# Retuning how many message rows the sync engine fetches per slot, and the spacing of the groups it serves

A Trainium2 kernel in raw Bass, reviewed for correctness before it was run.

## The reference

~~~python
import numpy as np
import jax
import jax.numpy as jnp
def _softmax(x, axis=-1):
    return jax.nn.softmax(x, axis=axis)
def _gelu(x):
    return jax.nn.gelu(x, approximate=True)
def _silu(x):
    return jax.nn.silu(x)
def _sigmoid(x):
    return jax.nn.sigmoid(x)
def _layernorm(x, axis=-1, eps=1e-05):
    m = jnp.mean(x, axis=axis, keepdims=True)
    v = jnp.var(x, axis=axis, keepdims=True)
    return (x - m) / jnp.sqrt(v + eps)
def _scatter_add(tgt, idx, src, axis=0):
    return tgt.at[idx].add(src)
def _segment_sum(src, seg, n):
    return jax.ops.segment_sum(src, seg, n)
kernel_name = 'mk_gnn_resnorm_d2_gnn_r32_619fd0'
def setup_inputs(seed: int=0):
    np.random.seed(seed)
    _w = jnp.asarray
    def _rec_inputs():
        import jax
        import jax.numpy as jnp
        _gk = jax.random.key(seed)
        x = -0.000202 + 1 * jax.random.normal(jax.random.fold_in(_gk, 1), (3125, 128), jnp.float32)
        src = jax.random.randint(jax.random.fold_in(_gk, 2), (100000,), 0, 3125, jnp.int32)
        dst = jax.random.randint(jax.random.fold_in(_gk, 3), (100000,), 0, 3125, jnp.int32)
        _o = jnp.argsort(dst, stable=True)
        src = src[_o]
        dst = dst[_o]
        edge_weight = jax.random.uniform(jax.random.fold_in(_gk, 13), (100000,), jnp.float32, 0.0, 1)
        return (x, src, dst, edge_weight)
    x, src, dst, edge_weight = _rec_inputs()
    def _L0_gnn_setup():
        import jax, jax.numpy as jnp
        import numpy as np
        N_NODES = 50000
        N_EDGES = 25000
        HID = 128
        key = jax.random.key(seed)
        ks = jax.random.split(key, 10)
        s_msg = 1.0 / np.sqrt(2 * HID + 1)
        s_u1 = 1.0 / np.sqrt(2 * HID)
        s_u2 = 1.0 / np.sqrt(HID)
        return {'z': jax.random.normal(ks[0], (N_NODES, HID), dtype=jnp.float32), 'edge_weight': jax.random.uniform(ks[1], (N_EDGES,), dtype=jnp.float32), 'edge_src': jax.random.randint(ks[2], (N_EDGES,), 0, N_NODES), 'edge_dst': jax.random.randint(ks[3], (N_EDGES,), 0, N_NODES), 'Wm': jax.random.normal(ks[4], (2 * HID + 1, HID), dtype=jnp.float32) * s_msg, 'bm': jax.random.normal(ks[5], (HID,), dtype=jnp.float32) * s_msg, 'W1': jax.random.normal(ks[6], (2 * HID, HID), dtype=jnp.float32) * s_u1, 'b1': jax.random.normal(ks[7], (HID,), dtype=jnp.float32) * s_u1, 'W2': jax.random.normal(ks[8], (HID, HID), dtype=jnp.float32) * s_u2, 'b2': jax.random.normal(ks[9], (HID,), dtype=jnp.float32) * s_u2}
    _L0_gnn_all = _L0_gnn_setup()
    _L0_gnn_in = {k: v for k, v in _L0_gnn_all.items() if k in ('Wm', 'bm', 'W1', 'b1', 'W2', 'b2')}
    del _L0_gnn_all
    def _L1_gnn_setup():
        import jax, jax.numpy as jnp
        import numpy as np
        N_NODES = 50000
        N_EDGES = 25000
        IN_CH, HID_CH, OUT_CH = (128, 256, 128)
        def _glorot(key, shape):
            fan_in, fan_out = (shape[1], shape[0])
            lim = float(np.sqrt(6.0 / (fan_in + fan_out)))
            return jax.random.uniform(key, shape, jnp.float32, -lim, lim)
        def _sage_conv(x, src, dst, Wl, bl, Wr, n_nodes):
            msg = x[src]
            agg = jax.ops.segment_sum(msg, dst, num_segments=n_nodes)
            deg = jax.ops.segment_sum(jnp.ones((src.shape[0],), x.dtype), dst, num_segments=n_nodes)
            mean = agg / jnp.maximum(deg, 1.0)[:, None]
            return mean @ Wl.T + bl + x @ Wr.T
        key = jax.random.key(seed)
        ks = jax.random.split(key, 8)
        x = jax.random.normal(ks[0], (N_NODES, IN_CH), jnp.float32)
        edge_index = jax.random.randint(ks[1], (2, N_EDGES), 0, N_NODES, jnp.int64)
        return {'x': x, 'edge_index': edge_index, 'W1l': _glorot(ks[2], (HID_CH, IN_CH)), 'b1l': jnp.zeros((HID_CH,), jnp.float32), 'W1r': _glorot(ks[3], (HID_CH, IN_CH)), 'W2l': _glorot(ks[4], (OUT_CH, HID_CH)), 'b2l': jnp.zeros((OUT_CH,), jnp.float32), 'W2r': _glorot(ks[5], (OUT_CH, HID_CH))}
    _L1_gnn_all = _L1_gnn_setup()
    _L1_gnn_in = {k: v for k, v in _L1_gnn_all.items() if k in ('W1l', 'b1l', 'W1r', 'W2l', 'b2l', 'W2r')}
    del _L1_gnn_all
    return {'x': x, 'src': src, 'dst': dst, 'edge_weight': edge_weight, 'L0_gnn_Wm': _L0_gnn_in['Wm'], 'L0_gnn_bm': _L0_gnn_in['bm'], 'L0_gnn_W1': _L0_gnn_in['W1'], 'L0_gnn_b1': _L0_gnn_in['b1'], 'L0_gnn_W2': _L0_gnn_in['W2'], 'L0_gnn_b2': _L0_gnn_in['b2'], 'L1_gnn_W1l': _L1_gnn_in['W1l'], 'L1_gnn_b1l': _L1_gnn_in['b1l'], 'L1_gnn_W1r': _L1_gnn_in['W1r'], 'L1_gnn_W2l': _L1_gnn_in['W2l'], 'L1_gnn_b2l': _L1_gnn_in['b2l'], 'L1_gnn_W2r': _L1_gnn_in['W2r']}
def reference(x, src, dst, edge_weight, L0_gnn_Wm, L0_gnn_bm, L0_gnn_W1, L0_gnn_b1, L0_gnn_W2, L0_gnn_b2, L1_gnn_W1l, L1_gnn_b1l, L1_gnn_W1r, L1_gnn_W2l, L1_gnn_b2l, L1_gnn_W2r):
    import jax
    import jax.numpy as jnp
    def _L0_gnn_ref(z, edge_weight, edge_src, edge_dst, Wm, bm, W1, b1, W2, b2):
        import jax, jax.numpy as jnp
        import numpy as np
        N_NODES = 50000
        N_EDGES = 25000
        HID = 128
        n, H = z.shape
        Wd, Ws, ww = (Wm[:H], Wm[H:2 * H], Wm[2 * H])
        msgs = z[edge_dst] @ Wd + z[edge_src] @ Ws + edge_weight[:, None] * ww[None, :] + bm
        agg = jax.ops.segment_max(msgs, edge_dst, num_segments=n)
        deg = jax.ops.segment_sum(jnp.ones_like(edge_weight), edge_dst, num_segments=n)
        agg = jnp.where(deg[:, None] > 0, agg, jnp.zeros((), dtype=z.dtype))
        W1a, W1b = (W1[:H], W1[H:])
        hidden = jax.nn.relu(z @ W1a + agg @ W1b + b1)
        return hidden @ W2 + b2
    def _L1_gnn_ref(x, edge_index, W1l, b1l, W1r, W2l, b2l, W2r):
        import jax, jax.numpy as jnp
        import numpy as np
        N_NODES = 50000
        N_EDGES = 25000
        IN_CH, HID_CH, OUT_CH = (128, 256, 128)
        def _glorot(key, shape):
            fan_in, fan_out = (shape[1], shape[0])
            lim = float(np.sqrt(6.0 / (fan_in + fan_out)))
            return jax.random.uniform(key, shape, jnp.float32, -lim, lim)
        def _sage_conv(x, src, dst, Wl, bl, Wr, n_nodes):
            msg = x[src]
            agg = jax.ops.segment_sum(msg, dst, num_segments=n_nodes)
            deg = jax.ops.segment_sum(jnp.ones((src.shape[0],), x.dtype), dst, num_segments=n_nodes)
            mean = agg / jnp.maximum(deg, 1.0)[:, None]
            return mean @ Wl.T + bl + x @ Wr.T
        src, dst = (edge_index[0], edge_index[1])
        n = x.shape[0]
        h = _sage_conv(x, src, dst, W1l, b1l, W1r, n)
        h = jax.nn.relu(h)
        out = _sage_conv(h, src, dst, W2l, b2l, W2r, n)
        return out
    edge_index = jnp.stack([src, dst])
    x = _layernorm(x + _L0_gnn_ref(x, edge_weight, src, dst, L0_gnn_Wm, L0_gnn_bm, L0_gnn_W1, L0_gnn_b1, L0_gnn_W2, L0_gnn_b2), axis=-1)
    x = _layernorm(x + _L1_gnn_ref(x, edge_index, L1_gnn_W1l, L1_gnn_b1l, L1_gnn_W1r, L1_gnn_W2l, L1_gnn_b2l, L1_gnn_W2r), axis=-1)
    return x
_drawn_inputs = setup_inputs
def setup_inputs(seed=0):
    import zlib
    import numpy as np
    out = dict(_drawn_inputs(seed))
    spreads = {'L1_gnn_b1l': (0.0, 0.1), 'L1_gnn_b2l': (0.0, 0.1)}
    factors = {'edge_weight': 8.0}
    for name, (base, spread) in spreads.items():
        noise = np.random.default_rng([zlib.crc32(name.encode()), seed]).standard_normal(out[name].shape)
        drawn = base * np.exp(spread * noise) if base else spread * noise
        out[name] = jnp.asarray(drawn.astype(out[name].dtype))
    for name, factor in factors.items():
        out[name] = (out[name] * factor).astype(out[name].dtype)
    return out
~~~

## The kernel before

This version passed the check below.

Parts that the change does not touch are left out, as marked.

~~~python
import concourse.bass as bass
from concourse import mybir
from contextlib import ExitStack
P = 128
N = 3125
F = 128
HID2 = 256
E = 100000
NT = -(-N // P)
LASTN = N - (NT - 1) * P
SB = 256
NS = -(-E // SB)
LASTE = E - (NS - 1) * SB
NG = -(-NS // 2)
BB = -(-NS // P)
BLAST = NS - (BB - 1) * P
EW = 2 * NG * SB
W = 13
COLS = NT * W
AW = N + W
AWORDS = NT * AW // 2
HR = 4
GR = 4
RAW = 5
EARLY = 2
MR = 2
WR = 2
RC = 16
XG = 4
NX = -(-NT // XG)
NODST = 4095
BIG = 1.7e38
EPS = 1e-5
SLACK = 32
NBL = -(-N // 512)
LATE = NT - 3
ROWS = 4
STEP = -(-P // ROWS)
OWN = tuple(range(STEP + 6, NG - 2, STEP))
MERGED = 22 * P
ORDER = (5, 0, 1, 2, 3, 4, 6)
NODES = "a source node, which is below N"
STARTS = "a superbatch's first destination node, which is below N"
def size(t):
    return LASTN if t == NT - 1 else P
def last_group(t):
    return min(NG - 1, 8 * t + 9)
def turn(t):
    return NG + 2 if t == NT - 1 else last_group(t)
def span(j):
    return (512 * j, 512 * j + 512) if j < 5 else (2560, MERGED) if j == 5 else (MERGED, N)
def plan():
    made = []
    for p in range(5):
        s = 32 * p + 38
        for q in range(p):
            made.append((s, p, 4 * q, 4 * q + 4, True))
            s += 2
        s = max(s, 32 * p + 49)
        for j in range(p + 1):
            made.append((s, j, 4 * p, 4 * p + 4, j == 0))
            s += 2
    for n, q in enumerate((4, 0, 1, 2, 3)):
        made.append((s + n, 5, 4 * q, 4 * q + 4, n > 0))
    for j in range(6):
        made.append((NG - 3 + j, j, 20, LATE, j == 0))
    return made
PIECES = plan()
LOADS = [c for c, p in enumerate(PIECES) if p[4]]
DRAIN = ((NG + 3, 0, 6), (NG + 4, 6, 10), (NG + 6, 10, 14), (NG + 8, 14, 18), (NG + 11, 18, LATE))
def landings(g):
    return sum(4 - (i in OWN) for i in range(g % GR, g + 1, GR))
def supers(g):
    return range(2 * g, min(2 * g + 2, NS))
def edges(g):
    return len(supers(g)) * SB
def gnn_kernel(nc, x, src, dst, w, Wm, bm, W1, b1, W2, b2, W1lT, b1l, W1rT, W2lT, b2l, W2rT, out):
    f32, i32, bf16, f16 = mybir.dt.float32, mybir.dt.int32, mybir.dt.bfloat16, mybir.dt.float16
    ALU, ACT = mybir.AluOpType, mybir.ActivationFunctionType
    def dram(name, shape, dt=f32):
        return nc.dram_tensor(name, shape, dt, kind="Internal").ap()
    zs_d = dram("zs_d", [NT * P, F])
    x1_d = dram("x1_d", [NT * P, F])
    r_d = dram("r_d", [NT * P, F])
    g_d = dram("g_d", [NT * P, F])
    parts_d = dram("parts_d", [NT * P, 3 * F], bf16)
    zr_d = dram("zr_d", [2 * P, NT * P])
    scale_d = dram("scale_d", [1, NT * P])
    mask_d = dram("mask_d", [1, EW + SB], bf16)
    wp_d = dram("wp_d", [3, EW], bf16)
    ww_d = dram("ww_d", [3, F], bf16)
    run_d = dram("run_d", [EW, F])
    ctx = ExitStack()
    with ctx:
        def sb(name, shape, dt=f32):
            return ctx.enter_context(nc.sbuf_tensor(name, shape, dt))
        def sem(name):
            return ctx.enter_context(nc.semaphore(name))
        def carve(base, *shapes):
            at, views = 0, []
            for dt, *dims in shapes:
                words = 1
                for d in dims:
                    words *= d
                words = -(-words // 2) if dt in (bf16, f16) else words
                v = base[:, at:at + words]
                v = v if dt == f32 else v.bitcast(dt)
                n = 1
                for d in dims:
                    n *= d
                v = v[:, 0:n]
                if len(dims) == 2:
                    v = v.rearrange("p (a b) -> p a b", b=dims[1])
                if len(dims) == 3:
                    v = v.rearrange("p (a b c) -> p a b c", b=dims[1], c=dims[2])
                if len(dims) == 4:
                    v = v.rearrange("p (a b c d) -> p a b c d", b=dims[1], c=dims[2], d=dims[3])
                at += words
                views.append(v)
            assert at <= base.shape[1], (at, base.shape)
            return views
        ident = sb("ident", [P, P])
        ones_b = sb("ones_b", [P, P], bf16)
        one_r = sb("one_r", [1, 1])
        eps = sb("eps", [P, 1])
        scale_c = sb("scale_c", [P, NT])
        large = sb("large", [P, 1], i32)
        cols = sb("cols", [P, 5])
        b2_c = sb("b2_c", [P, F])
        ww9 = sb("ww9", [P, F], bf16)
        w1a, w1b, wc, w2 = (sb(n, [P, F]) for n in ("w1a", "w1b", "wc", "w2"))
        w1r = sb("w1r", [P, HID2])
        st = sb("st", [P, 2, 6])
        mv = sb("mv", [P, 2, 2])
        sd = sb("sd", [P, 2])
        rs = sb("rs", [P, 2])
        bm_c, b1_c, c0_c, b1l_c = cols[:, 0:1], cols[:, 1:2], cols[:, 2:3], cols[:, 3:5]
        adj_w = sb("adj_w", [P, AWORDS])
        adj = adj_w[:, :].bitcast(bf16).rearrange("p (h n) -> p h n", n=AW)
        (xin, xT, zs_s, dst_i, src_i, w_s, dst_f, src_f, hi_i, hi_f, lo_f, rel, key_f, ends_f, key3_f, key2_f, res,
         wp_s, mask_s, io_i, num_i, num_f, dn_i, dn_f, bad, over, wd, wdT, ww_row, ww_res, ww_p, none_s) = carve(
            adj_w,
            (f32, NT, F), (f32, NT * P), (f32, NT, F),
            (i32, BB, SB), (i32, BB, SB), (f32, BB, SB), (f32, BB, SB), (f32, BB, SB), (i32, BB, SB), (f32, BB, SB),
            (f32, BB, SB), (f32, BB, SB), (f32, BB, SB), (f32, BB, SB), (f32, BB, SB), (f32, BB, P), (f32, BB, SB),
            (bf16, 3, BB, SB), (bf16, BB, SB),
            (i32, 512), (i32, BB), (f32, BB), (i32, BB), (f32, BB), (f32, 4, BB), (f32, 5), (f32, F), (f32, F),
            (f32, F), (f32, F), (bf16, 3, F), (bf16, 2))
        AREA = 15776
        area = sb("area", [P, AREA])
        (aggT, xr, xTt, hasB, tmp, hT, pt, zr, scB, edge,
         src_n, lo_n, key_n, key3_n, key2_n, gring, hot_l, hot_d, hot_x, S, St, mask, sel, i_key, i_hi, i_rel, quad, raw_w) = carve(
            area,
            (f32, AW), (f32, F), (f32, P), (bf16, P), (f32, P), (f32, P), (bf16, 3, F), (f32, 2, P), (f32, P), (bf16, WR, 512),
            (i32, 2, NS), (f32, 2, NS), (f32, 2, NS), (bf16, 2, 2 * NG), (bf16, NS + 1),
            (f32, GR * 4, F),
            (bf16, HR, 2, P), (bf16, HR, 2, COLS), (bf16, HR, NT + 1),
            (f32, 2, 512), (f32, 512), (bf16, MR, 512), (f32, 2, 2, 2, W),
            (f16, COLS + 1), (bf16, NT + 1), (bf16, W + 1), (bf16, 4, 3 * F), (f32, 1024))
        raw_l = raw_w.rearrange("p (a b) -> p a b", b=512)
        quads = quad, raw_w[:, 0:6 * F].bitcast(bf16).rearrange("p (a b) -> p a b", b=3 * F)
        own = raw_w[:, 6 * F:8 * F].rearrange("p (a f) -> p a f", f=F)
        src_e = raw_w[:, 5 * F:5 * F + 4 * EARLY].bitcast(i32)
        ws = quad.rearrange("p a b -> p (a b)").bitcast(f32)[:, 0:F]
        def raw(g):
            return aggT[:, 512 * g:512 * g + 512] if g < 3 else raw_l[:, g - 3, :]
        wp9 = edge.rearrange("p a b -> p (a b)")
        d0_r = edge[64:65].bitcast(i32).rearrange("p a b -> p (a b)")
        own_r = edge[96:97].bitcast(i32)
        (_, x1_0, gres, b2b, _, w1l, w2_0, gparts, late, w2_1, sc_0, zrT, hB, sc_1, x1_1) = carve(
            area,
            (f32, AW), (f32, 2, 2, F), (f32, 2, F), (f32, F), (f32, 384 - F), (f32, HID2), (f32, HID2),
            (bf16, NT, 3 * F), (bf16, NT - 20, 3 * F), (f32, HID2), (f32, 512), (f32, 2, 512), (f32, 2, 2, 512),
            (f32, 512), (f32, 2, 2, F))
        w2lr, scT = (w2_0, w2_1), (sc_0, sc_1)
        def x1g(n):
            return (x1_0, x1_1)[n % 4 // 2][:, n % 2]
        def part(h):
            return gparts[:, h, :] if h < 20 else late[:, h - 20, :]
        xr_last = gparts[:, NT - 1, :].bitcast(f32)[:, 0:F]
        def x_rows(t):
            return xr_last if t == NT - 1 else xr
        hT_last = gparts[:, NT - 2, :].bitcast(f32)[:, 0:F]
        def hid(t):
            return hT_last if t == NT - 1 else hT
        rx, yv, yo = carve(area, (f32, 3, F), (f32, 3, F), (f32, 3, F))
        (q_idx, q_mask, q_wp, q_on, q_rows, q_S, q_carry, q_out, node_i, node, q_dst_i, q_dst, q_junk, q_acc, q_cnt, q_has, q_scl,
         q_end, q_e, q_x, q_xT, q_a, q_aT, q_h, q_y, q_o, q_r, q_wd, q_w1l, q_w2l, q_w2r, q_bm, q_b2l, q_one) = carve(
            adj_w,
            (i32, 2), (bf16, SB), (bf16, SB), (f32, SB), (f32, 2, F), (f32, SB), (f32, 1), (f32, 2, P), (i32, NT), (f32, NT),
            (i32, SB), (f32, SB), (f32, 2 * NT, SB), (f32, 2, NT), (f32, 2, NT), (f32, NT), (f32, NT),
            (i32, NT), (f32, F), (f32, F), (f32, P), (f32, F), (f32, P), (f32, 2, P), (f32, F), (f32, F), (f32, F),
            (f32, F), (f32, HID2), (f32, 2, F), (f32, 2, F), (f32, F), (f32, F), (f32, P))
        bank = [ctx.enter_context(nc.psum_tensor(f"bank{i}", [P, 512], f32)) for i in range(8)]
        T_BANK, S_BANK, L_BANK, A_BANK, M0, M1 = bank[0:2], bank[2], bank[3], bank[4:6], bank[6], bank[7]
        clean, consts, order = sem("clean"), sem("consts"), sem("order")
        l_x = [sem(f"l_x{i}") for i in range(4)]
        l_src, l_dst, l_w, l_next, l_starts, l_ws, l_par, l_ww = (
            sem(n) for n in ("l_src", "l_dst", "l_w", "l_next", "l_starts", "l_ws", "l_par", "l_ww"))
        l_first, src_f_ready, src_T, src_ready = sem("l_first"), sem("src_f_ready"), sem("src_T"), sem("src_ready")
        dst_f_ready, rows_ready = sem("dst_f_ready"), [sem(f"row_ready{i}") for i in range(4)]
        nat_T, nat_sb = sem("nat_T"), sem("nat_sb")
        w_high, w_rest, w_mid, w_ready0, w_ready = (sem(n) for n in ("w_high", "w_rest", "w_mid", "w_ready0", "w_ready"))
        ww_ready, ww_stored = sem("ww_ready"), sem("ww_stored")
        x_T, x_sb, zs_ps, zs_sb, zs_st = sem("x_T"), sem("x_sb"), sem("zs_ps"), sem("zs_sb"), sem("zs_st")
        wp_st0, wp_st, mask_ready, mask_st = sem("wp_st0"), sem("wp_st"), sem("mask_ready"), sem("mask_st")
        bad_ready, bad_ps, large_ready = sem("bad_ready"), sem("bad_ps"), sem("large_ready")
        wd_T, wd_sb, wc_ps, wc_sb = sem("wd_T"), sem("wd_sb"), sem("wc_ps"), sem("wc_sb")
        raw_ps, raw_sb = sem("raw_ps"), sem("raw_sb")
        l_own_r, l_own = sem("l_own_r"), [sem(f"l_own{i}") for i in range(2)]
        landed = [sem(f"landed{i}") for i in range(GR)]
        l_mask = [sem(f"l_mask{i}") for i in range(MR)]
        l_wp = [sem(f"l_wp{i}") for i in range(WR)]
        l_quad, piece_ps, acc_sb = [sem(f"l_quad{i}") for i in range(2)], sem("piece_ps"), sem("acc_sb")
        t_ps, scanned, sT_ps, st_sb = sem("t_ps"), sem("scanned"), sem("sT_ps"), sem("st_sb")
        made, picked, ae_ps, ae_sb = sem("made"), sem("picked"), sem("ae_ps"), sem("ae_sb")
        l_xr, xr_sb, deg_ps, scale_sb, scale_st = (
            sem(n) for n in ("l_xr", "xr_sb", "deg_ps", "scale_sb", "scale_st"))
        v_ps, hid_sb, o_ps, y_sb, var_sb, sd_sb = (sem(n) for n in ("v_ps", "hid_sb", "o_ps", "y_sb", "var_sb", "sd_sb"))
        x1_sb, x1_T, x1T_sb, zr_ps, zr_sb, parts_sb = (
            sem(n) for n in ("x1_sb", "x1_T", "x1T_sb", "zr_ps", "zr_sb", "parts_sb"))
        x1_st, zr_st = sem("x1_st"), sem("zr_st")
        l_parts = [sem(f"l_parts{i}") for i in range(3)]
        l_tail, l_b2, l_zr, l_sc, l_x1 = sem("l_tail"), sem("l_b2"), sem("l_zr"), [sem(f"l_sc{i}") for i in range(2)], [sem(f"l_x1{i}") for i in range(4)]
        l1_ps, mean_sb, h1_ps, h1_pre, h1_sb = (sem(n) for n in ("l1_ps", "mean_sb", "h1_ps", "h1_pre", "h1_sb"))
        gr_ps, g_high, g_rest, g_mid, g_sb, r_sb = (sem(n) for n in ("gr_ps", "g_high", "g_rest", "g_mid", "g_sb", "r_sb"))
        r_st = [sem(f"r_st{i}") for i in range(2)]
        l_rx = [sem(f"l_rx{i}") for i in range(3)]
        l2_ps, l2_free, z_var, z_sd, out_sb = (sem(n) for n in ("l2_ps", "l2_free", "z_var", "z_sd", "out_sb"))
        out_st = [sem(f"out_st{i}") for i in range(3)]
        q_begin, q_noded, q_noted, q_in = sem("q_begin"), sem("q_noded"), sem("q_noted"), [sem(f"q_in{q}") for q in range(3)]
        q_counted, q_tile = sem("q_counted"), [sem(f"q_tile{q}") for q in range(3)]
        q_got = [sem(f"q_got{q}") for q in range(3)]
        q_ends = [sem(f"q_ends{q}") for q in range(3)]
        q_pe, q_act, q_dve = sem("q_pe"), sem("q_act"), sem("q_dve")
        block = ctx.enter_context(nc.Block())
        IN, LANDED = 96, 32
        PE_RUN, ACT_RUN, DVE_RUN = 2 * NS, NS, 3 * NS + 1
        PE_TILE, ACT_TILE, DVE_TILE = (5, 3, 0), (4, 2, 1), (7, 2, 5)
        DVE_COUNT = 3 * NS + 5
# ... lines 241 to 259 left out
        SLOTS = NG + 5 + 17
        PAIRS = [(t, min(2, NT - t)) for j in ORDER for t in range(4 * j, min(4 * j + 4, NT), 2)]
# ... lines 262 to 268 left out
        def _(sp):
# ... lines 270 to 330 left out
            def usual():
# ... lines 332 to 357 left out
                def own_rows(k):
                    for i, g in enumerate(OWN):
                        at = (4 * g + 3) * P
                        if k == g - STEP - 2:
                            if i >= 2:
                                sp.wait_ge(t_ps, OWN[i - 2] + 1)
                            sp.dma_start(own_r[:, i % 2, 0:P], src[at:at + P].rearrange("(o e) -> o e", o=1)).then_inc(l_own_r, 16)
                        for r in range(max(0, (k - g + STEP) * ROWS), min(P, (k - g + STEP + 1) * ROWS)):
                            if r == 0:
                                sp.wait_ge(l_own_r, 16 * (i + 1))
                            if r % ROWS == 0:
                                nodes[:] = nc.values_load_multi_w_load_instructions(
                                    own_r[:, i % 2, r:r + ROWS], engines=[mybir.EngineType.SP], min_val=0, max_val=N - 1,
                                    skip_runtime_bounds_check_because=NODES)[1]
                            sp.dma_start(own[r:r + 1, i % 2, :], zs_d[bass.ds(nodes[r % ROWS], 1), :]).then_inc(l_own[i % 2], 16)
                sp.wait_ge(wp_st, 16 * (BB - 1))
                sp.wait_ge(zs_st, 16 * NX)
# ... lines 375 to 1460 left out
_INS = ["x", "src", "dst", "edge_weight", "L0_gnn_Wm", "L0_gnn_bm", "L0_gnn_W1", "L0_gnn_b1", "L0_gnn_W2", "L0_gnn_b2",
        "L1_gnn_W1l", "L1_gnn_b1l", "L1_gnn_W1r", "L1_gnn_W2l", "L1_gnn_b2l", "L1_gnn_W2r"]
_TRANSPOSED = ["L1_gnn_W1l", "L1_gnn_W1r", "L1_gnn_W2l", "L1_gnn_W2r"]
def kernel(**inputs):
# ... lines 1465 to 1470 left out
    for name in _INS:
# ... lines 1472 to 1474 left out
        args.append(nc.dram_tensor(f"in_{name}_dram", a.shape, _mybir.dt.from_np(a.dtype), kind="ExternalInput").ap())
    args.append(nc.dram_tensor("out_0_dram", (N, F), _mybir.dt.float32, kind="ExternalOutput").ap())
# ... lines 1477 to 1480 left out
~~~

## The change

Some edge groups have their fourth 128-row chunk fetched row by row by the sync engine's DMA queue, so that the GpSimd gathers carry less work. The change raises the rows fetched per slot from four to five. The prefetch of one chunk then takes 26 slots instead of 32, and seven groups rather than five can be served this way. The spacing, the list of groups and the expected landing counts all follow from the same constant.

~~~diff
--- before.py
+++ after.py
@@ -33,9 +33,9 @@
 EPS = 1e-5
 SLACK = 32
 NBL = -(-N // 512)
 LATE = NT - 3
-ROWS = 4
+ROWS = 5
 STEP = -(-P // ROWS)
 OWN = tuple(range(STEP + 6, NG - 2, STEP))
 MERGED = 22 * P
 ORDER = (5, 0, 1, 2, 3, 4, 6)
~~~

## The check

The check is the build for the chip, then a run in the instruction-level simulator with its race detector on. The run must end, and the outputs must be finite and agree with the reference within bounds. The ways it can end:

A. it passes
B. a data race: two accesses to the same memory (SBUF, PSUM or DRAM) that nothing orders, a PSUM bank conflict among them
C. a semaphore race: a wait that different increments can meet, or an increment or clear that is not ordered with a wait and can change what the wait sees
D. deadlock or hang: instructions wait on each other for ever, whether the build finds the cycle, the simulator stops, or the run times out
E. NaN or inf turns up in an output or on the way
F. wrong values: finite, but they differ from the reference by more than the check allows
G. a read of memory that was never written or still holds another tile's data, or an access out of bounds
H. the build refuses the kernel: no space, an operand or instruction that the hardware rules do not allow, or a check of the builder such as low-precision accumulation
I. the chip stops the program with an error

## The review, before the run

**Derived constants.** `NS` = 391 and `NG` = 196. `STEP` goes from 32 to 26. `OWN` goes from 38, 70, 102, 134, 166 to 32, 58, 84, 110, 136, 162, 188. The largest chunk start is (4·188+3)·128 = 96640, and its 128 edges end below `E` = 100000, so `src[at:at + P]` stays in range.

**Trips of `own_rows`.** Rows for group g are issued at k = g−26 … g−1.
- The first 25 trips issue five rows each. The last covers `range(125, min(128, 130))`, which is three rows, for 128 in total.
- At k = g the range starts at 130 and is empty.
- Each batch starts at a multiple of 5, so `r % ROWS == 0` reloads `nodes` before its use, and `nodes[r % ROWS]` picks the matching register.
- The first index load is still at k = 4 and the first row at k = 6. The order against the early use of `raw_w` through `raw(4)` is therefore unchanged for slot 0, and slot 1 starts at k = 32.

**Least trusted place.** 5 does not divide 128. The last index read is `own_r[:, i % 2, r:r + ROWS]` with r = 125, which covers words 125..129. The DMA fills only `own_r[:, i % 2, 0:P]`.
- The view is `edge[96:97]` as int32, so each slot has 256 words. The slice is legal and does not enter the other slot.
- Words 128 and 129 have no visible writer in this phase. They are loaded into `nodes[3]` and `nodes[4]`.
- Only rows 125, 126 and 127 follow, using `nodes[0..2]`. The next batch replaces all five registers, so the two strays never form a DMA address.
- The load is an integer register load with `skip_runtime_bounds_check_because`. NaN fill there does not enter floating-point data. The risk is a simulator check on the load itself, either for unwritten bytes or for the stated 0..N−1 range.

**`own` and `own_r` reuse.** Index list i goes to slot i%2 at k = `OWN[i-1]`−2. Before it, for i ≥ 2, comes `sp.wait_ge(t_ps, OWN[i - 2] + 1)`, which should place the PE's read of the older rows first. The SP's register reads of the older list ended at k = `OWN[i-2]`−1. Lists i and i−1 overlap in time but use different slots.

**Semaphores.**
- `l_own_r`: list i is waited on at `16 * (i + 1)` at k = `OWN[i-1]`. List i+1 is issued at k = `OWN[i]`−2, after that wait, so no other increment can meet it.
- `l_own`: each fill adds 128·16 = 2048. Slot 0 now has four fills (8192) and slot 1 has three. A refill starts only after the `t_ps` wait.
- `landed`: `landings(g)` sums `4 - (i in OWN)` along each ring slot. `OWN` now alternates between residues 0 and 2 mod 4, where it used to be always 2. The formula covers both, provided the hidden gather loop tests membership in `OWN`.

**Memory overlap.** `own` is `raw_w[:, 6F:8F]`, words 15519..15774 of `area`. The second quad buffer ends at word 6F of `raw_w`, and the second layout ends at word 15426, so the later last group (188) meets neither. `w1l` and `w2_0` do overlap `edge`. Their loads are hidden, but a load ordered after the PE's last groups is also after the SP's index reads, because group 188 needs the fetched rows.

**Deadlock.** The last rows of a group still go out at k = g−1, as before. Group 188 now falls among the pieces at slots 187..191. A hidden SP wait in slot 187 or earlier for PE work in slot 188 would close a cycle. The same window held no such group before, so this is a real but small doubt. The reuse wait itself looks back 24 slots and is safe.

**Numerics and build.** The same rows reach the same chunk by another route, so the arithmetic is unchanged. One more live register on SP should fit.

The over-read is untidy, but its values are dead. On the visible code nothing reaches an output.

A 0.53, B 0.04, C 0.02, D 0.11, E 0.01, F 0.03, G 0.21, H 0.04, I 0.01

Forecast: A

## The result

The version read memory that it had not written, or went out of bounds.

~~~text
RuntimeError: Attempt to read data for sbuf tensor area (id: 25) accessed memory that's partially uninitialized
~~~

## The repair

A later version passed the same check. Against the failing version:

~~~diff
--- before.py
+++ after.py
@@ -361,19 +361,19 @@
                         if k == g - STEP - 2:
                             if i >= 2:
                                 sp.wait_ge(t_ps, OWN[i - 2] + 1)
                             sp.dma_start(own_r[:, i % 2, 0:P], src[at:at + P].rearrange("(o e) -> o e", o=1)).then_inc(l_own_r, 16)
                         for r in range(max(0, (k - g + STEP) * ROWS), min(P, (k - g + STEP + 1) * ROWS)):
                             if r == 0:
                                 sp.wait_ge(l_own_r, 16 * (i + 1))
                             if r % ROWS == 0:
                                 nodes[:] = nc.values_load_multi_w_load_instructions(
-                                    own_r[:, i % 2, r:r + ROWS], engines=[mybir.EngineType.SP], min_val=0, max_val=N - 1,
+                                    own_r[:, i % 2, r:min(P, r + ROWS)], engines=[mybir.EngineType.SP], min_val=0, max_val=N - 1,
                                     skip_runtime_bounds_check_because=NODES)[1]
                             sp.dma_start(own[r:r + 1, i % 2, :], zs_d[bass.ds(nodes[r % ROWS], 1), :]).then_inc(l_own[i % 2], 16)
                 sp.wait_ge(wp_st, 16 * (BB - 1))
                 sp.wait_ge(zs_st, 16 * NX)
                 for k in range(NG + 5):
                     if 2 <= k < NG and k % 2 == 0:
                         load_weights(k // 2)
                     if 2 <= k < NG:
                         load_edges(k)
~~~

## Why

**The fault.** The change sets `ROWS = 5`, and 5 does not divide `P` = 128. The index read in `own_rows` takes a full batch every time: `own_r[:, i % 2, r:r + ROWS]`. The rows of a group start their batches at r = 0, 5, …, 125, so the last read covers words 125 to 129.

The list was loaded by `sp.dma_start(own_r[:, i % 2, 0:P], src[at:at + P]...)`, which writes words 0 to 127. Words 128 and 129 of the slot lie outside it. The slice is still legal. `edge` is carved as `(bf16, WR, 512)`, so `own_r = edge[96:97].bitcast(i32)` has 256 words per slot, and no shape check fires.

**The order of events.** The first group in `OWN` is now 26 + 6 = 32. Its list is fetched at k = 32 − 26 − 2 = 4, and its rows go out from k = 6. The batch at r = 125 comes where (k − 32 + 26)·5 = 125, which is k = 31.

The batches before it stay inside words 0 to 124. The one at r = 125 asks for three written words and two that were not. The simulator tracks written memory and stops on the read: `sbuf tensor area (id: 25) accessed memory that's partially uninitialized`. `own_r` is a view of `edge`, and `edge` is carved from `area`, so the tensor named fits.

With `ROWS = 4` the last batch started at 124 and ended at word 127. The same line was sound only because 4 divides 128.

**Nothing in the printed code uses the stray words.** The row loop stops at `min(P, ...)`, so after r = 125 only `nodes[0]` to `nodes[2]` address a DMA. The next group begins at r = 0 and reloads `nodes`. The row loop had a clamp at `P`, but the index slice had none.

**The repair.** The only changed line clamps the slice: `own_r[:, i % 2, r:min(P, r + ROWS)]`. The last read becomes words 125 to 127, all of them written by the list's DMA and ordered by `sp.wait_ge(l_own_r, 16 * (i + 1))`. The list `nodes` then gets three values, and the three rows left use exactly those.

This is a cure and not a silencing. The read now matches what was loaded, instead of the spare words being filled. It holds for all seven groups, since each ends with the same three-row batch.

The repaired version passed with `ROWS = 5`, `STEP` = 26 and the seven groups unchanged. The landing counts, the reuse of the two slots, and the place of group 188 among the late pieces therefore had no part in the failure.

**What is not settled.** The message names the tensor but neither the bytes nor the instruction. That the read at r = 125 is the one rests on the arithmetic and on the one-line repair. Whether the helper reads the words in one instruction or several is not visible. Setting `ROWS` to another divisor of 128, such as 8, would also avoid the short batch. That is not run.

## On a chip

By the code printed here, probably only the checker objects: the two extra words lie inside `own_r`'s own slot, and the registers they fill address no row DMA before `nodes` is reloaded. This rests on the visible code alone. What the load helper does with an out-of-range value, given `skip_runtime_bounds_check_because`, is not shown, and no chip run is shown.

## The review in hindsight

The review found the cause and chose another letter. It worked out that the last read "covers words 125..129", that the DMA fills only `0:P`, and that "Words 128 and 129 have no visible writer in this phase". It called this the least trusted place and gave G 0.21.

The wrong step is the close: "The over-read is untidy, but its values are dead." That treats the use of a value as the thing checked. The review had itself named the alternative, "a simulator check on the load itself", and the check does act there. The remark that NaN fill "does not enter floating-point data" answers E and says nothing about G.

No left-out line was needed to rank G first. The DMA's `0:P` against a read to word 129 shows the mismatch, and what stayed open was whether some hidden line wrote those words and whether the check acts on this register load. Its clearing of the semaphores, slot reuse and landing counts agrees with the repaired run.

## What to carry to other kernels

When a batch size changes, test whether it still divides the extent, and follow the last, short batch through every slice it forms. A clamp on the loop does not clamp a slice inside it. The simulator here objected to the read itself, so showing that the extra values are never used does not clear an over-read. A view with spare room behind the filled part can let such a read pass the shape checks.
